# A change to a kernel

A Trainium2 kernel in raw Bass. Each change is traced through the code before it is run; then its result is given, and at the end why.

## The inputs

The reference program's inputs, by name, type and shape:

~~~text
x: float32 [4, 512, 256]
ctx_1024: float32 [4, 1601, 256]
mask_Bx1xSxS2_if1: int32 [4, 1, 512, 1601]
L0_attn_W_qkv: float32 [256, 768]
L0_attn_b_qkv: float32 [768]
L0_attn_ln_w: float32 [256]
L0_attn_ln_b: float32 [256]
L0_xattn_Wq: float32 [256, 256]
L0_xattn_Wk: float32 [256, 256]
L0_xattn_Wv: float32 [256, 256]
L0_xattn_Wo: float32 [256, 256]
L0_xattn_bo: float32 [256]
L0_ffn_router_w: float32 [64, 256]
L0_ffn_correction_bias: float32 [64]
L0_ffn_up_w: float32 [64, 256, 128]
L0_ffn_down_w: float32 [64, 128, 256]
L0_ffn_shared_up_w: float32 [256, 512]
L0_ffn_shared_down_w: float32 [512, 256]
~~~

## The kernel

This version passes the check below. Parts that the changes do not touch are left out, as marked.

~~~python
import concourse.bass as bass
from concourse import mybir
from contextlib import ExitStack
F32, BF16, I32 = mybir.dt.float32, mybir.dt.bfloat16, mybir.dt.int32
F32R = mybir.dt.float32r
ALU, ACT, AX = mybir.AluOpType, mybir.ActivationFunctionType, mybir.AxisListType
P = 128
B, T, D = 4, 512, 256
S2 = 1601
H, HD = 16, 16
SPAN = 64
E, I_MOE, I_SHARED = 64, 128, 512
EXPERTS = E + I_SHARED // I_MOE
G, TOPK_GROUP, K_TOP = 8, 4, 8
ROUTE_SCALE = 2.5
EPS = 1e-5
# ... lines 17 to 19 left out
TT = T // P
NT = B * TT
# ... lines 22 to 24 left out
GH = 4
# ... lines 26 to 57 left out
MAX_SPAN = [(0, 11), (0, 11), (1, 11), (0, 13)]
def semaphores(ctx, nc, names):
    return {n: ctx.enter_context(nc.semaphore(n)) for n in names.split()}
def as_range(sems):
    numbers = sorted(s.num for s in sems)
    assert numbers == list(range(numbers[0], numbers[0] + len(numbers)))
    return range(numbers[0], numbers[-1] + 1)
def decoder_layer(nc, x, xT, ctxT, mask, w_qkv, b_qkv, ln_w, ln_b, wqT, wkT, wvT, woT, bo,
                  router_wT, correction, up_w, down_w, out):
# ... lines 67 to 81 stand in the diff
            return ctx.enter_context(nc.sbuf_tensor(name, shape, dt))
        band = sb("band", [P, 2 * P])
        w_qkv_sb = sb("w_qkv_sb", [P, DC, 3 * D])
        wq_sb = sb("wq_sb", [P, DC, D])
# ... lines 86 to 121 left out
        stats = sb("stats", [P, TT, 6])
        mv = sb("mv", [P, TT, 2])
        ve = sb("ve", [P, TT])
        rstd = sb("rstd", [P, TT])
        mx = sb("mx", [P, 4, TT * GH])
        m_two = sb("m_two", [P, 2, TT * GH])
        m_full = sb("m_full", [P, TT * GH])
        m_rest = sb("m_rest", [P, TT * GH])
# ... lines 130 to 136 stand in the diff
            ctx, nc,
            "s_x s_ctx s_mask s_bias s_step s_qk_sb s_v_sb s_band_sb s_u s_rest s_first s_second s_third "
            "s_var s_rstd s_normed s_summed s_x1 s_x1T_sb s_vx_sb s_flag s_dve s_store0 s_store1 s_store2 s_kl0 s_kl1 s_kl2 "
            "s_max s_max_taken s_mp s_mT s_mr s_st s_exp s_pv s_oTs "
            "s_tr s_on s_tr2 s_onT s_y s_residual s_x2 s_next")
        S = per_batch
        s_store = [S["s_store0"], S["s_store1"], S["s_store2"]]
        s_kl = [S["s_kl0"], S["s_kl1"], S["s_kl2"]]
        class Link:
            def __init__(self, dve):
                self.dve, self.n = dve, 0
            def __call__(self, ins):
                self.n += 1
                ins.then_inc(S["s_dve"], 1)
                self.dve.wait_ge(S["s_dve"], self.n)
        def norm_stats(link, dve, src):
            for t in range(TT):
                nc.vector.bn_stats(stats[:, t, :], src[:, t, :]).then_inc(S["s_dve"], 1)
                link.n += 1
            dve.wait_ge(S["s_dve"], link.n)
            for t in range(TT):
                nc.vector.bn_aggr(mv[:, t, :], stats[:, t, :]).then_inc(S["s_dve"], 1)
                link.n += 1
            dve.wait_ge(S["s_dve"], link.n)
            nc.vector.tensor_scalar(ve[:], mv[:, :, 1], EPS, None, ALU.add).then_inc(S["s_var"], 1)
        def norm_apply(link, dve, count, src, dst):
            dve.wait_ge(S["s_rstd"], count)
            for t in range(TT):
                nc.vector.tensor_scalar(dst[:, t, :], src[:, t, :], mv[:, t, 0:1], rstd[:, t:t + 1],
                                        ALU.subtract, ALU.mult).then_inc(S["s_dve"], 1)
                link.n += 1
            dve.wait_ge(S["s_dve"], link.n)
        def rsqrt(pool, n):
            pool.wait_ge(S["s_var"], n + 1)
            nc.gpsimd.tensor_tensor(rstd[:], ve[:], power[:], ALU.pow).then_inc(S["s_rstd"], 1)
        def pool_residual(pool):
            pool.wait_ge(S["s_normed"], 1)
            nc.gpsimd.tensor_tensor(u_sb[:], u_sb[:], bcast_rows(lnw_sb[:], TT), ALU.mult).then_inc(S["s_summed"], 1)
            pool.wait_ge(S["s_summed"], 1)
            nc.gpsimd.tensor_tensor(u_sb[:], u_sb[:], bcast_rows(lnb_sb[:], TT), ALU.add).then_inc(S["s_summed"], 1)
            pool.wait_ge(S["s_summed"], 2)
            nc.gpsimd.tensor_tensor(u_sb[:], u_sb[:], x_sb[:], ALU.add).then_inc(S["s_summed"], 1)
        def bcast_rows(ap, n):
            return ap.rearrange("p (a d) -> p a d", a=1).to_broadcast([P, n, ap.shape[1]])
        def taken(n):
# ... lines 182 to 185 left out
        def pe_step(pe, n, banks):
            kind, i = STEPS[n][:2]
            bk = banks[n % len(banks)]
            if n >= len(banks):
                pe.wait_ge(*taken(n - len(banks)))
            if kind == "qk":
                if i == 0:
                    pe.wait_ge(S["s_x"], 32)
# ... lines 194 to 220 left out
            elif kind == "piece":
# ... lines 222 to 226 left out
                weight, source = (wq_sb, x1T_sb) if is_q else (wk_sb, ctx_sb)
# ... lines 228 to 277 left out
        def pool_mask(pool, t):
            pool.wait_ge(S["s_mask"], 16 * (t + 1))
            nc.gpsimd.tensor_scalar(bias_next[:, t, :], mask_sb[:], 0.0, MASKED,
                                    ALU.is_equal, ALU.mult).then_inc(S["s_bias"], 1)
        def dve_step(dve, link, n, banks):
            kind, i = STEPS[n][:2]
            bk = banks[n % len(banks)]
            if kind == "v":
                dve.wait_ge(S["s_step"], n + 1)
                nc.vector.tensor_tensor(v_sb[:, 2 * i:2 * i + 2, :], ps[:, bk, :].rearrange("p (t d) -> p t d", d=D),
                                        bcast_rows(v_bias[:], 2), ALU.add).then_inc(S["s_v_sb"], 1)
# ... lines 289 to 323 left out
        def load_ctx(sp, row):
            sp.dma_start(ctx_sb[:], ctxT[row, :].rearrange("(c p) n -> p c n", p=P)).then_inc(S["s_ctx"], 16)
        def load_mask(sp, mask_row, t):
            if t:
                sp.wait_ge(S["s_bias"], t)
            sp.dma_start(mask_sb[:], mask[mask_row(t), :]).then_inc(S["s_mask"], 16)
# ... lines 330 to 344 left out
        def pe_max(pe, n, slot):
            part, j, t = n % 4, n // 4 % GH, n // 16 % TT
# ... lines 347 to 353 left out
        def dve_max(dve, n, terms):
            part, j, t = n % 4, n // 4 % GH, n // 16 % TT
            c0, w = MAX_CHUNKS[part]
            dve.wait_ge(S["s_max"], n + 1)
            nc.vector.tensor_tensor_reduce(
                out=ps[:, n % MAX_BANKS, 0:w], in0=ps[:, n % MAX_BANKS, 0:w], in1=terms[:, t, c0:c0 + w], scale=1.0, scalar=LOWEST,
                op0=ALU.add, op1=ALU.max, accum_out=mx[:, part, t * GH + j:t * GH + j + 1]).then_inc(S["s_max_taken"], 1)
# ... lines 361 to 383 left out
        def attend(batch, row, mask_row, ctx_row, next_batch, stored, zero_rows, following):
            score_banks = SCORE_BANKS + ([] if following else STEP_BANKS)
            groups_max = NG if following else NG - 1
            def chunk_range(g, k):
                first, last = MAX_SPAN[g]
# ... lines 389 to 392 left out
            with nc.Block(no_gpsimd_drain=True) as block:
                @block.sync
                def _(sp):
# ... lines 396 to 401 left out
                    def group(g):
                        before = SLOT.index(SLOT[g])
                        sp.wait_ge(S["s_st"], GH * KT * (before + 1))
# ... lines 405 to 418 left out
                def _(pe):
                    def score_tile(n, masked):
# ... lines 421 to 431 left out
                        last.then_inc(S["s_st"], 1)
# ... lines 433 to 470 left out
                @block.scalar
                def _(act):
                    def take_outputs(g):
# ... lines 474 to 481 stand in the diff
                            if g < NG - 1 and k == MAX_SPAN[g][1] + 1:
                                act_max_rows(act, g + 1, SLOT[g + 1])
                            for j in range(GH):
                                n = i * GH + j
                                act.wait_ge(S["s_st"], n + 1)
# ... lines 487 to 540 left out
        def hand_over_residual(pool):
            nc.gpsimd.tensor_tensor(x1_sb[:], x1_next[:], bcast_rows(bo_sb[:], TT), ALU.add).then_inc(S["s_next"], 1)
# ... lines 543 to 545 left out
        def project(row, next_batch, following):
            with nc.Block(no_gpsimd_drain=True) as block:
                @block.sync
                def _(sp):
# ... lines 550 to 553 left out
                    sp.dma_start(x2_dram[row, :].rearrange("(t p) d -> p t d", p=P), x2_sb).then_inc(s_x2_out, 16)
                    if following:
                        sp.wait_ge(s_kl[1], 32 * 2)
# ... lines 557 to 563 stand in the diff
                        for g in range(NG):
                            last = nc.tensor.transpose(ps[:, t, g * P:(g + 1) * P], oT_sb[:, g, t * P:(t + 1) * P], ident[:])
                        last.then_inc(S["s_tr"], 1)
# ... lines 567 to 592 left out
                def _(dve):
# ... lines 594 to 597 left out
                    for t in range(TT):
# ... lines 599 to 601 left out
                        nc.vector.tensor_tensor(on_sb[:, t, :].rearrange("p (h d) -> p h d", h=H), heads[:, :, 0:HD],
                                                rsum[:, t, :].rearrange("p (h a) -> p h a", a=1).to_broadcast([P, H, HD]),
                                                ALU.mult).then_inc(S["s_on"], 1)
                    for t in range(TT):
                        dve.wait_ge(S["s_y"], t + 1)
                        nc.vector.tensor_tensor(u_sb[:, t, :], ps[:, t, 0:D], x1_sb[:, t, :], ALU.add).then_inc(S["s_residual"], 1)
# ... lines 608 to 610 left out
                    nc.vector.engine_nop().then_inc(S["s_x2"], 1)
        with nc.Block(no_gpsimd_drain=True) as block:
            @block.sync
            def _(sp):
# ... lines 615 to 619 left out
                for dst, src in ((v_bias, b_qkv[2 * D:3 * D]), (lnw_sb, ln_w), (lnb_sb, ln_b), (bo_sb, bo)):
                    sp.dma_start(dst[:], src.rearrange("(a n) -> a n", a=1).to_broadcast([P, D])).then_inc(s_weights, 16)
                load_ctx(sp, slice(0, D))
                sp.sem_inc(s_x2_out, 16)
                sp.wait_ge(s_weights, 16 * 10)
            @block.gpsimd
            def _(pool):
# ... lines 627 to 632 stand in the diff
                nc.gpsimd.affine_select(out=band[:], in_=band[:], compare_op=ALU.is_ge, fill=0.0,
                                        base=0, pattern=[[1, 2 * P]], channel_multiplier=-1).then_inc(s_const, 1)
                pool.wait_ge(s_const, 1)
                nc.gpsimd.affine_select(out=band[:], in_=band[:], compare_op=ALU.is_ge, fill=0.0,
                                        base=SPAN - 1, pattern=[[-1, 2 * P]], channel_multiplier=1).then_inc(s_const, 1)
                pool.wait_ge(s_const, 2)
            @block.vector
            def _(dve):
                nc.vector.memset(v_aug[:, :, :, HD:HD + 1], 1.0).then_inc(s_ones, 1)
                nc.vector.memset(k_flat[ROWS:ROWS + MROWS, :].bitcast(F32), TWO_ONES).then_inc(s_ones, 1)
# ... lines 643 to 649 stand in the diff
            @block.sync
            def _(sp):
                def mask_row(t):
                    return slice(t * P, (t + 1) * P)
# ... lines 654 to 666 left out
            def _(pe):
# ... lines 668 to 670 left out
                for n in range(GROUP_CHUNKS):
                    pe_max(pe, n, 0)
                pe_max_rows(pe, 1)
# ... lines 674 to 679 stand in the diff
                        act_second(act, n - 1)
                act.wait_ge(S["s_vx_sb"], -(-KT // 2))
                hand_over(act)
# ... lines 683 to 713 left out
        with nc.Fori(0, B - 1) as b:
            attend(bass.ds(b, 1), bass.ds(b * T + T, T), lambda t: bass.ds(b * T + (T + t * P), P),
                   bass.ds(b * D + D, D), bass.ds(b + 1, 1), b * 16 + 16, bass.ds(b * ZERO_ROWS, ZERO_ROWS), following=True)
            project(bass.ds(b * T, T), bass.ds(b + 1, 1), following=True)
            nc.all_engine_barrier(sems_to_clear=as_range(per_batch.values()))
        attend(slice(B - 1, B), None, None, None, None, 16 * B, None, following=False)
        project(slice((B - 1) * T, B * T), None, following=False)
# ... lines 721 to 748 stand in the diff
        power = sb("power_m", [P, 4])
        scores = sb("scores", [P, NT, E])
        sfc = sb("sfc", [P, NT, E])
        work = sb("work", [P, NT, E])
        work2 = sb("work2", [P, NT, E])
        sel = sfc[:].rearrange("p t e -> p (t e)").bitcast(BF16)[:, 0:NT * E].rearrange("p (t e) -> p t e", e=E)
        before = sfc[:].rearrange("p t e -> p (t e)").bitcast(BF16)[:, NT * E:].rearrange("p (t e) -> p t e", e=E)
        m1 = sb("m1", [P, NT * G])
        m2 = sb("m2", [P, NT * G])
        cnt = sb("cnt", [P, NT * G])
# ... lines 759 to 767 stand in the diff
        steps_i = sb("steps_i", [P, NT], I32)
        block_i = sb("block_i", [P, 2], I32)
        block_f = sb("block_f", [P, 2])
        blocks = sb("blocks", [P, E])
# ... lines 772 to 793 stand in the diff
            return ap.rearrange("p (n a) -> p n a", a=1).to_broadcast([P, ap.shape[1], k])
        def each_tile(ap):
# ... lines 796 to 803 stand in the diff
                for q in range(B):
                    sp.dma_start(x2[:, q * TT:(q + 1) * TT, :],
                                 x2_dram[q * T:(q + 1) * T, :].rearrange("(t p) d -> p t d", p=P)).then_inc(S[f"r_x{q}"], 16)
                sp.dma_start(router_sb[:], router_wT.rearrange("(c p) n -> p c n", p=P)).then_inc(S["r_load"], 16)
                sp.dma_start(corr_sb[:], correction.rearrange("(a n) -> a n", a=1).to_broadcast([P, E])).then_inc(S["r_load"], 16)
                def load_experts(to, first, count, sem):
                    for c in range(DC):
                        sp.dma_start(w_all[:, to:to + count, c * P:(c + 1) * P],
                                     up_w[first:first + count, c * P:(c + 1) * P, :].rearrange("e p i -> p e i")).then_inc(sem, 16)
                    sp.dma_start(w_all[:, to:to + count, D:2 * D],
                                 down_w[first:first + count].rearrange("e i d -> i e d")).then_inc(sem, 16)
                load_experts(SH0, E, SHARED, S["m_wsh"])
                for e in range(0, SH0, 4):
# ... lines 817 to 843 stand in the diff
                    sp.dma_start(out_v[:, 4 * q:4 * q + 4, :], acc[:, 4 * q:4 * q + 4, :]).then_inc(S["m_store"], 16)
                sp.wait_ge(S["m_store"], 64)
            @block.tensor
            def _(pe):
                for t in range(NT):
                    if t % TT == 0:
                        pe.wait_ge(S[f"r_x{t // TT}"], 16)
                    if t >= 4:
                        pe.wait_ge(S["r_xTs"], t - 3)
                    for c in range(DC):
                        last = nc.tensor.transpose(ps[:, 4 + t % 4, c * P:(c + 1) * P], x2[:, t, c * P:(c + 1) * P], ident[:])
                    last.then_inc(S["r_xT"], 1)
                pe.wait_ge(S["r_load"], 32)
                for q in range(4):
                    pe.wait_ge(S["r_xTs"], 4 * q + 4)
# ... lines 859 to 861 left out
                    last.then_inc(S["r_logitT"], 1)
                for q in range(4):
                    pe.wait_ge(S["r_logitTs"], q + 1)
# ... lines 865 to 867 left out
                last.then_inc(S["r_logit"], 1)
                def shared_up(q):
                    for s in range(SHARED):
                        n = SHARED * q + s
                        if n >= 2:
                            pe.wait_ge(S["m_sr"], n - 1)
# ... lines 874 to 876 left out
                        last.then_inc(S["m_su"], 1)
                def shared_down(q):
                    pe.wait_ge(S["m_sq"], SHARED * (q + 1))
                    for v in range(2):
                        m = 2 * q + v
                        if m >= 2:
                            pe.wait_ge(S["m_sy"], m - 1)
# ... lines 884 to 888 left out
                        last.then_inc(S["m_sd"], 1)
                pe.wait_ge(S["m_wsh"], 48)
# ... lines 891 to 895 left out
                pe.wait_ge(S["r_sel"], 1)
                pe.wait_ge(S["r_sconst"], 2)
# ... lines 898 to 901 left out
                nc.tensor.matmul(ps[:, 4, 0:E], ones_sq[:], whole[:], start=True, stop=True).then_inc(S["r_rank"], 1)
                shared_up(3)
                shared_down(2)
                pe.wait_ge(S["r_expert"], 1)
                for h in range(2):
# ... lines 907 to 912 stand in the diff
                        pe.wait_ge(S["m_xT"], p - 1)
                    for u in range(2):
                        for c in range(DC):
                            last = nc.tensor.transpose(ps[:, p % 2, (2 * u + c) * P:(2 * u + c + 1) * P],
                                                       x_in[:, p % XRING, u, c * P:(c + 1) * P], ident[:])
                    last.then_inc(S["m_T"], 1)
                def up(p, at):
                    pe.wait_ge(S["m_xT"], p + 1)
                    if p >= 2:
                        pe.wait_ge(S["m_R"], p - 1)
# ... lines 923 to 926 left out
                    last.then_inc(S["m_U"], 1)
                def turn_hidden(p):
                    pe.wait_ge(S["m_R"], p + 1)
                    if p >= 2:
                        pe.wait_ge(S["m_Q"], p - 1)
                    for u in range(2):
                        last = nc.tensor.transpose(ps[:, 4 + p % 2, u * P:(u + 1) * P], rb[:, p % 2, u * P:(u + 1) * P], ident[:])
                    last.then_inc(S["m_Th"], 1)
                def down(p, at):
                    pe.wait_ge(S["m_Q"], p + 1)
                    if p >= 2:
                        pe.wait_ge(S["m_Y"], p - 1)
                    for u in range(2):
# ... lines 940 to 946 stand in the diff
                for i in range(PAIRS + 3):
                    if i < PAIRS:
                        turn(i)
                    if 1 <= i <= PAIRS:
# ... lines 951 to 962 left out
            def _(act):
                for t in range(NT):
                    act.wait_ge(S["r_xT"], t + 1)
                    nc.scalar.copy(x2T[:, :, t * P:(t + 1) * P],
                                   ps[:, 4 + t % 4, 0:D].rearrange("p (c q) -> p c q", c=DC)).then_inc(S["r_xTs"], 1)
                for q in range(4):
                    act.wait_ge(S["r_logitT"], q + 1)
                    nc.scalar.copy(logitT[:, q * 512:(q + 1) * 512], ps[0:E, q, :]).then_inc(S["r_logitTs"], 1)
                act.wait_ge(S["r_logit"], 1)
                nc.scalar.activation(work[:].rearrange("p t e -> p (t e)"), ps[:, 4:6, :].rearrange("p a b -> p (a b)"),
                                     ACT.Exp, scale=-1.0).then_inc(S["r_exp"], 1)
                def shared_relu(q):
                    if q >= 2:
                        act.wait_ge(S["m_sd"], 2 * (q - 1))
                    for s in range(SHARED):
                        n = SHARED * q + s
                        act.wait_ge(S["m_su"], n + 1)
                        nc.scalar.activation(h_shared[:, q % 2, s, :], ps[:, n % 2, :], ACT.Relu).then_inc(S["m_sr"], 1)
                def shared_take(q):
                    for v in range(2):
                        m = 2 * q + v
                        act.wait_ge(S["m_sd"], m + 1)
                        if m >= 2:
                            act.wait_ge(s_ss[m % 2], 16 * (m // 2))
                        nc.scalar.copy(y_shared[:, m % 2, :, :].rearrange("p t d -> p (t d)"), ps[:, 2 + v, :]).then_inc(S["m_sy"], 1)
# ... lines 988 to 995 left out
                for i in range(PAIRS + 2):
                    if i < PAIRS:
                        act.wait_ge(S["m_T"], i + 1)
                        if i >= 2:
                            act.wait_ge(S["m_U"], i - 1)
                        nc.scalar.copy(xTb[:, i % 2, :], ps[:, i % 2, :]).then_inc(S["m_xT"], 1)
                    if i >= 2:
                        p = i - 2
                        act.wait_ge(S["m_Th"], p + 1)
                        if p >= 2:
                            act.wait_ge(S["m_D"], p - 1)
                        nc.scalar.activation(hTb[:, p % 2, :], ps[:, 4 + p % 2, 0:2 * P], ACT.Square).then_inc(S["m_Q"], 1)
            @block.gpsimd
# ... lines 1009 to 1021 stand in the diff
                        n = SHARED * q + s
                        pool.wait_ge(S["m_sr"], n + 1)
# ... lines 1024 to 1047 stand in the diff
                def link(ins):
                    n[0] += 1
# ... lines 1050 to 1060 stand in the diff
                link(nc.vector.reciprocal(scores[:], work[:]))
                link(nc.vector.tensor_tensor(sfc[:], scores[:], each_tile(corr_sb[:]), ALU.add))
                link(nc.vector.tensor_reduce(m1[:], by_group(sfc), AX.X, ALU.max))
                link(nc.vector.tensor_tensor(by_group(work), by_group(sfc), over(m1[:], E // G), ALU.is_equal))
# ... lines 1065 to 1082 left out
                for t in range(NT):
                    n[0] += 1
                    nc.vector.max(top8[:, t, :], work[:, t, :]).then_inc(S["r_dve"], 1)
                dve.wait_ge(S["r_dve"], n[0])
                for t in range(NT):
                    n[0] += 1
                    nc.vector.match_replace(work2[:, t, :], top8[:, t, :], work[:, t, :], LOWEST).then_inc(S["r_dve"], 1)
                dve.wait_ge(S["r_dve"], n[0])
                link(nc.vector.tensor_scalar(sel, work2[:], LOWEST / 2, None, ALU.is_lt))
                link(nc.vector.memset(before[:, 0, :], 0.0))
                for t in range(1, NT):
                    link(nc.vector.tensor_tensor(before[:, t, :], before[:, t - 1, :], sel[:, t - 1, :], ALU.add))
                nc.vector.tensor_tensor(whole[:], before[:, NT - 1, :], sel[:, NT - 1, :], ALU.add).then_inc(S["r_sel"], 1)
                link(nc.vector.tensor_tensor(work2[:], sel, scores[:], ALU.mult))
# ... lines 1097 to 1103 stand in the diff
                                             steps[:].rearrange("p (a t) -> p a t", a=1).to_broadcast([P, E, NT]), ALU.is_gt))
                link(nc.vector.tensor_reduce(blocks[:], fits, AX.X, ALU.add))
                link(nc.vector.tensor_tensor_scan(ends[:], ones_e[:], blocks[:], 0.0, ALU.mult, ALU.add))
                link(nc.vector.tensor_tensor(base[:], ends[:], blocks[:], ALU.subtract))
                link(nc.vector.tensor_scalar(base[:], base[:], float(P), 1.0, ALU.mult, ALU.add))
                link(nc.vector.tensor_tensor(work[:], ps[:, 6:8, :].rearrange("p a (t e) -> p (a t) e", e=E), each_tile(base[:]), ALU.add))
                link(nc.vector.tensor_tensor(work[:], work[:], sel, ALU.mult))
                for t in range(NT):
                    n[0] += 1
# ... lines 1113 to 1131 stand in the diff
                            dve.wait_ge(S["m_Th"], p - 1)
                        nc.vector.tensor_scalar(rb[:, p % 2, :], ps[:, 2 + p % 2, 0:2 * P], 0.0, None, ALU.max).then_inc(S["m_R"], 1)
# ... lines 1134 to 1172 stand in the diff
           L0_ffn_correction_bias, L0_ffn_up_w, L0_ffn_down_w, L0_ffn_shared_up_w, L0_ffn_shared_down_w):
    import numpy as np
    import concourse.bacc as bacc
# ... lines 1176 to 1181 left out
    given = {
# ... lines 1183 to 1202 left out
~~~

## The check

Each version is built for the chip and then run in the instruction-level simulator with its race detector on. The run must end, and the outputs must be finite and agree with the reference within bounds. A version can fail by a data race, a semaphore race, a deadlock, NaN or inf, wrong values, a read of memory that it has not written, or a refusal by the build. The simulator fills memory that was never written with NaN and refuses most reads of bytes that still belong to an earlier tile. The race detector takes semaphore waits and drains, with what follows from them, as order. Queue order serves between TensorE's matmuls and transposes, except in the row-tile case below; on another engine it does not order a compute instruction's write after an earlier compute instruction's read, whatever the distance. It also counts as data races, when nothing orders them, two engines on one PSUM bank and 32-partition quadrant, reads included; two matmuls from different row tiles of one tiling mode into one bank and quadrant; and two Pool instructions in which different Q7 cores both read or both write the same 16 partitions, the cores being counted from each operand's start partition. A wait on an engine's compute instruction covers its earlier compute instructions. Most reads of SBUF or PSUM bytes last written under another tensor's name are refused, padding included.

## Change 1, to the kernel above

~~~diff
--- before.py
+++ after.py
@@ -67,15 +67,16 @@
     k_dram = nc.dram_tensor("k_dram", (B, ROWS, H, S2), BF16).ap()
     q_dram = nc.dram_tensor("q_dram", (B, ROWS, H, T), BF16).ap()
     x2_dram = nc.dram_tensor("x2_dram", (B * T, D), F32).ap()
-    xs_dram = nc.dram_tensor("xs_dram", (BLOCKS * P, D), F32).ap()
+    xs_dram = nc.dram_tensor("xs_dram", (BLOCKS * P, ROW), F32).ap()
+    sums = [nc.dram_tensor(f"sum{a}_dram", (B * T + P, D), F32).ap() for a in range(SUMS)]
     with ExitStack() as ctx:
         ident = ctx.enter_context(nc.sbuf_tensor("ident", [P, P], F32))
         ident_bf = ctx.enter_context(nc.sbuf_tensor("ident_bf", [P, P], BF16))
         ps = ctx.enter_context(nc.psum_tensor("ps", [P, 8, 512], F32))
-        attention(nc, ident, ident_bf, ps, k_dram, q_dram, x2_dram, xs_dram, x, xT, ctxT, mask,
+        attention(nc, ident, ident_bf, ps, k_dram, q_dram, x2_dram, xs_dram, sums, x, xT, ctxT, mask,
                   w_qkv, b_qkv, ln_w, ln_b, wqT, wkT, wvT, woT, bo)
-        mixture(nc, x2_dram, xs_dram, ident, ps, router_wT, correction, up_w, down_w, out)
-def attention(nc, ident, ident_bf, ps, k_dram, q_dram, x2_dram, xs_dram, x, xT, ctxT, mask,
+        mixture(nc, x2_dram, xs_dram, sums, ident, ps, router_wT, correction, up_w, down_w, out)
+def attention(nc, ident, ident_bf, ps, k_dram, q_dram, x2_dram, xs_dram, sums, x, xT, ctxT, mask,
               w_qkv, b_qkv, ln_w, ln_b, wqT, wkT, wvT, woT, bo):
     with ExitStack() as ctx:
         def sb(name, shape, dt=F32):
@@ -130,7 +131,7 @@
         m_parts = sb("m_parts", [P, TT * GH, MROWS], BF16)
         rsum = sb("rsum", [P, TT, H])
         lowest_sum = sb("lowest_sum", [1, 1])
-        zeros = sb("zeros", [P, D])
+        no_row = sb("no_row", [P, ROW])
         once = semaphores(ctx, nc, "s_weights s_ident0 s_ident s_const s_ones s_x2_out s_zeroed")
         s_weights, s_ident0, s_ident, s_const, s_ones, s_x2_out, s_zeroed = once.values()
         per_batch = semaphores(
@@ -474,8 +475,8 @@
                         act.wait_ge(S["s_pv"], (g + 1) * KT)
                         nc.scalar.copy(oT_sb[:, g, :], ps[:, OUT_BANK, :]).then_inc(S["s_oTs"], 1)
                     if following:
-                        act.dma_start(xs_dram[zero_rows, :].rearrange("(p n) d -> p n d", p=P),
-                                      zeros[:].rearrange("p (a d) -> p a d", a=1).to_broadcast([P, ZERO_ROWS // P, D])).then_inc(s_zeroed, 16)
+                        act.dma_start(xs_dram[zero_rows, :].rearrange("(n p) d -> p n d", p=P),
+                                      no_row[:].rearrange("p (a d) -> p a d", a=1).to_broadcast([P, ZERO_ROWS // P, ROW])).then_inc(s_zeroed, 16)
                     for g in range(NG):
                         for k in range(KT):
                             i = g * KT + k
@@ -557,7 +558,7 @@
                         sp.wait_ge(s_kl[2], 32)
                     else:
                         sp.wait_ge(s_x2_out, 16 * (B + 1))
-                        sp.wait_ge(s_zeroed, 16 * (B - 1))
+                        sp.wait_ge(s_zeroed, 16 * (B - 1 + SUMS))
                 @block.tensor
                 def _(pe):
                     for t in range(TT):
@@ -627,6 +628,7 @@
                 nc.gpsimd.memset(ident[:], 0.0).then_inc(s_ident0, 1)
                 nc.gpsimd.memset(band[:], 1.0 / (D * SPAN) ** 0.5).then_inc(s_ident0, 1)
                 nc.gpsimd.memset(power[:], -0.5).then_inc(s_ident0, 1)
+                nc.gpsimd.iota(no_row[:, ID:ROW].bitcast(I32), pattern=[[0, ROW - ID]], base=B * T, channel_multiplier=1).then_inc(s_ident0, 1)
                 pool.wait_ge(s_ident0, 2)
                 nc.gpsimd.affine_select(out=ident[:], in_=ident[:], compare_op=ALU.not_equal, fill=1.0,
                                         base=0, pattern=[[-1, P]], channel_multiplier=1).then_inc(s_ident, 1)
@@ -643,7 +645,7 @@
                 dve.wait_ge(s_ident, 1)
                 nc.vector.tensor_copy(ident_bf[:], ident[:]).then_inc(s_ones, 1)
                 nc.vector.memset(ones_bf[:], 1.0).then_inc(s_ones, 1)
-                nc.vector.memset(zeros[:], 0.0).then_inc(s_ones, 1)
+                nc.vector.memset(no_row[:, 0:ID], 0.0).then_inc(s_ones, 1)
                 nc.vector.memset(ps[:, OUT_BANK, :], 0.0).then_inc(s_ones, 1)
                 dve.wait_ge(s_ones, 6)
         with nc.Block(no_gpsimd_drain=True) as block:
@@ -674,6 +676,12 @@
                 pe_step(pe, len(STEPS) - 1, FIRST_BANKS)
             @block.scalar
             def _(act):
+                act.wait_ge(s_ones, 6)
+                act.wait_ge(s_ident0, 4)
+                for a in range(SUMS):
+                    first = NT if a < 2 else 0
+                    act.dma_start(sums[a][first * P:, :].rearrange("(n p) d -> p n d", p=P),
+                                  no_row[:, 0:D].rearrange("p (a d) -> p a d", a=1).to_broadcast([P, NT + 1 - first, D])).then_inc(s_zeroed, 16)
                 for n in range(len(STEPS)):
                     act_step(act, n, FIRST_BANKS)
                     if n and STEPS[n - 1][0] == "piece":
@@ -721,28 +729,28 @@
 DVE_NORM = 3 * TT
 DVE_PREPARE = 2 * DVE_NORM + 1
 DVE_ATTEND = 5 * NG
-def mixture(nc, x2_dram, xs_dram, ident, ps, router_wT, correction, up_w, down_w, out):
-    ys_dram = nc.dram_tensor("ys_dram", (BLOCKS * P, D), F32).ap()
-    shared_dram = nc.dram_tensor("shared_dram", (NT * P, D), F32).ap()
+def mixture(nc, x2_dram, xs_dram, sums, ident, ps, router_wT, correction, up_w, down_w, out):
     with ExitStack() as ctx:
         def sb(name, shape, dt=F32):
             return ctx.enter_context(nc.sbuf_tensor(name, shape, dt))
         w_flat = sb("w_flat", [P, E * 2 * D])
         w_all = w_flat[:].rearrange("p (e n) -> p e n", e=E)
-        x2 = sb("x2", [P, NT, D])
+        rows = sb("rows", [P, NT, ROW])
+        x2 = rows[:, :, 0:D]
+        given = rows[:, :, D:ID]
         early = sb("early", [P, 2 * NT * D])
         x2T = early[:, 0:NT * D].rearrange("p (c n) -> p c n", c=DC)
         h_shared = early[:, NT * D:].rearrange("p (b s n) -> p b s n", b=2, s=SHARED)
         logitT = early[0:E, NT * D:NT * D + NT * P]
-        x_in = early[:, 0:2048].rearrange("p (b u d) -> p b u d", b=XRING, u=2)
-        xTb = early[:, 2048:3072].rearrange("p (b n) -> p b n", b=2)
-        rb = early[:, 3072:3584].rearrange("p (b n) -> p b n", b=2)
-        hTb = early[:, 3584:4096].rearrange("p (b n) -> p b n", b=2)
-        yb = early[:, 4096:5632].rearrange("p (b u d) -> p b u d", b=YRING, u=2)
+        x_in = rows[:].rearrange("p (b u) d -> p b u d", u=2)
+        xTb = early[:, 0:1024].rearrange("p (b n) -> p b n", b=2)
+        rb = early[:, 1024:1536].rearrange("p (b n) -> p b n", b=2)
+        hTb = early[:, 1536:2048].rearrange("p (b n) -> p b n", b=2)
+        yb = early[:, 2048:2048 + YRING * 2 * D].rearrange("p (b u d) -> p b u d", b=YRING, u=2)
+        acc = early[:, NT * D:2 * NT * D].rearrange("p (t d) -> p t d", t=NT)
         w_shared = w_all[:, SH0:SH0 + SHARED, :]
         y_shared = w_flat[:, (SH0 + SHARED) * 2 * D:].rearrange("p (b t d) -> p b t d", b=2, t=2)
-        yg = w_flat[:, 0:2 * K_TOP * D].rearrange("p (b k d) -> p b k d", b=2, k=K_TOP)
-        acc = w_flat[:, 2 * K_TOP * D:2 * K_TOP * D + NT * D].rearrange("p (t d) -> p t d", t=NT)
+        part = w_flat[:, 0:SUMS * NT * D].rearrange("p (a t d) -> p a t d", a=SUMS, t=NT)
         router_sb = sb("router_sb", [P, DC, E])
         corr_sb = sb("corr_sb", [P, E])
         lower = sb("lower", [P, G, G])
@@ -759,9 +767,15 @@
         top8 = sb("top8", [P, NT, K_TOP])
         total = sb("total", [P, NT])
         idx = sb("idx", [P, NT, K_TOP], I32)
-        weight8 = sb("weight8", [P, NT, K_TOP])
+        taken = work[:, 0:4, :].rearrange("p (a u) e -> p a u e", u=2)
+        weight = sb("weight", [P, BLOCKS])
+        of_block = sb("of_block", [P, BLOCKS])
+        columns_i = sb("columns_i", [P, E], I32)
+        columns = sb("columns", [P, E])
+        expert_row = scores[0:1, 2:6, :].rearrange("p a e -> p (a e)")
+        ones_row = sb("ones_row", [1, P])
         strict = sb("strict", [P, P], BF16)
-        strict_f = sb("strict_f", [P, P])
+        strict_f = work2[:, 0:2, :].rearrange("p a e -> p (a e)")
         ones_sq = sb("ones_sq", [P, P], BF16)
         whole = sb("whole", [P, E], BF16)
         steps = sb("steps", [P, NT])
@@ -772,22 +786,24 @@
         ones_e = sb("ones_e", [P, E])
         ends = sb("ends", [P, E])
         base = sb("base", [P, E])
-        le = sb("le", [P, 2, E])
+        le = scores[:, 0:2, :]
         expert = sb("expert", [P, 2])
         offsets = sb("offsets", [1, 2 * P], I32)
         stats = sb("stats_m", [P, NT, 6])
         mv = sb("mv_m", [P, NT, 2])
         ve = sb("ve_m", [P, NT])
         rstd = sb("rstd_m", [P, NT])
-        S = semaphores(ctx, nc, "r_x0 r_x1 r_x2 r_x3 r_load r_const0 r_const r_sconst r_xT r_xTs r_logitT r_logitTs r_logit r_exp r_dve "
-                                "r_sel r_rank r_idx r_expert r_expertT r_offsets r_weights8 "
-                                "m_wsh m_w m_wlast m_su m_sr m_sq m_sd m_sy m_ss0 m_ss1 m_scatter "
-                                "m_x0 m_x1 m_x2 m_x3 m_T m_xT m_U m_R m_Th m_Q m_D m_Y m_st0 m_st1 m_st2 "
-                                "m_acc m_g0 m_g1 m_comb m_var m_rstd m_final m_store")
-        s_x = [S[f"m_x{b}"] for b in range(XRING)]
-        s_st = [S[f"m_st{b}"] for b in range(YRING)]
+        S = semaphores(ctx, nc, "r_x0 r_x1 r_x2 r_x3 r_id r_load r_const0 r_const r_sconst r_xT r_xTs r_logitT r_logitTs r_logit r_exp r_dve "
+                                "r_sel r_rank r_idx r_given r_expert r_expertT r_offsets r_of_block r_table "
+                                "m_wsh m_w m_wlast m_su m_sr m_sq m_sd m_sy m_ss0 m_ss1 m_x2 m_scatter "
+                                "m_in0 m_in1 m_in2 m_in3 m_in4 m_in5 m_in6 m_in7 m_T m_xT m_U m_R m_Th m_Q m_D m_weight m_Y "
+                                "m_sum0 m_sum1 m_sum2 m_sum3 m_part0 m_part1 m_part2 m_part3 m_half m_var m_rstd m_final m_store")
+        s_x = [S[f"m_in{b}"] for b in range(XRING)]
+        s_sum = [S[f"m_sum{a}"] for a in range(SUMS)]
         s_ss = [S["m_ss0"], S["m_ss1"]]
-        s_g = [S["m_g0"], S["m_g1"]]
+        s_part = [S[f"m_part{q}"] for q in range(4)]
+        def summed(engine, n):
+            engine.wait_ge(s_sum[n % SUMS], 16 * (n // SUMS + 1))
         def by_group(ap):
             return ap[:].rearrange("p t (g e) -> p (t g) e", g=G)
         def over(ap, k):
@@ -796,8 +812,6 @@
             return ap.rearrange("p (a e) -> p a e", a=1).to_broadcast([P, NT, ap.shape[1]])
         def pair_rows(dram, p):
             return dram[2 * P * p:2 * P * (p + 1), :].rearrange("(u q) d -> q u d", q=P)
-        def stores_of(ring, b):
-            return len(range(b, PAIRS, ring))
         with nc.Block(no_gpsimd_drain=True) as block:
             @block.sync
             def _(sp):
@@ -817,27 +831,28 @@
                     load_experts(e, e, min(4, SH0 - e), S["m_w"])
                 for m in range(NT // 2):
                     sp.wait_ge(S["m_sy"], m + 1)
-                    sp.dma_start(pair_rows(shared_dram, m), y_shared[:, m % 2, :, :]).then_inc(s_ss[m % 2], 16)
+                    sp.dma_start(pair_rows(sums[0], m), y_shared[:, m % 2, :, :]).then_inc(s_ss[m % 2], 16)
                 for b in range(2):
                     sp.wait_ge(s_ss[b], 16 * (NT // 4))
                 sp.wait_ge(S["m_sd"], NT // 2)
                 load_experts(SH0, SH0, E - SH0, S["m_wlast"])
-                def load_pair(p):
+                for q in range(B):
+                    sp.wait_ge(S[f"r_x{q}"], 16)
+                    sp.dma_start(sums[1][q * T:(q + 1) * T, :].rearrange("(t p) d -> p t d", p=P),
+                                 x2[:, q * TT:(q + 1) * TT, :]).then_inc(S["m_x2"], 16)
+                sp.wait_ge(S["m_x2"], 64)
+                sp.wait_ge(S["m_scatter"], 16 * NT * K_TOP)
+                for p in range(PAIRS):
                     if p >= XRING:
-                        sp.wait_ge(S["m_T"], p - XRING + 1)
+                        summed(sp, 2 * (p - XRING))
+                        summed(sp, 2 * (p - XRING) + 1)
                     sp.dma_start(x_in[:, p % XRING, :, :], pair_rows(xs_dram, p)).then_inc(s_x[p % XRING], 16)
-                def store_pair(p):
-                    sp.wait_ge(S["m_Y"], p + 1)
-                    sp.dma_start(pair_rows(ys_dram, p), yb[:, p % YRING, :, :]).then_inc(s_st[p % YRING], 16)
-                sp.wait_ge(S["m_scatter"], 16 * NT * K_TOP)
-                for p in range(XRING):
-                    load_pair(p)
-                for i in range(PAIRS + 3):
-                    if i + XRING < PAIRS:
-                        load_pair(i + XRING)
-                    if i >= 3:
-                        store_pair(i - 3)
-                sp.dma_start(acc, shared_dram.rearrange("(t p) d -> p t d", p=P)).then_inc(S["m_acc"], 16)
+                for n in range(BLOCKS - SUMS, BLOCKS):
+                    summed(sp, n)
+                for q in range(4):
+                    for a in range(SUMS):
+                        sp.dma_start(part[:, a, 4 * q:4 * q + 4, :],
+                                     sums[a][q * T:(q + 1) * T, :].rearrange("(t p) d -> p t d", p=P)).then_inc(s_part[q], 16)
                 out_v = out.rearrange("(t p) d -> p t d", p=P)
                 for q in range(4):
                     sp.wait_ge(S["m_final"], 4 * q + 4)
@@ -907,6 +922,8 @@
                     last = nc.tensor.transpose(ps[0:1, 5, h * P:(h + 1) * P], expert[:, h:h + 1], ident[:])
                 last.then_inc(S["r_expertT"], 1)
                 shared_down(3)
+                pe.wait_ge(S["r_offsets"], 2)
+                nc.tensor.matmul(ps[:, 4, 0:BLOCKS], ones_row[:], expert_row[:, 0:BLOCKS], start=True, stop=True).then_inc(S["r_of_block"], 1)
                 def turn(p):
                     pe.wait_ge(s_x[p % XRING], 16 * (p // XRING + 1))
                     if p >= 2:
@@ -940,7 +957,7 @@
                         last = nc.tensor.matmul(ps[:, 6 + p % 2, u * D:(u + 1) * D], hTb[:, p % 2, u * P:(u + 1) * P],
                                                 w_flat[:, bass.ds(at[2 * p + u] + D, D)], start=True, stop=True)
                     last.then_inc(S["m_D"], 1)
-                pe.wait_ge(S["r_offsets"], 1)
+                pe.wait_ge(S["r_table"], 1)
                 pe.wait_ge(S["m_w"], 48 * (-(-SH0 // 4)))
                 pe.wait_ge(S["m_wlast"], 48)
                 at = {}
@@ -1009,13 +1026,15 @@
             def _(pool):
                 nc.gpsimd.memset(lower[:], 1.0).then_inc(S["r_const0"], 1)
                 nc.gpsimd.memset(power[:], -0.5).then_inc(S["r_const0"], 1)
-                nc.gpsimd.memset(strict_f[:], 1.0).then_inc(S["r_const0"], 1)
+                nc.gpsimd.memset(strict_f, 1.0).then_inc(S["r_const0"], 1)
                 nc.gpsimd.iota(block_i[:], pattern=[[P, 2]], base=0, channel_multiplier=1).then_inc(S["r_const0"], 1)
                 nc.gpsimd.iota(steps_i[:], pattern=[[P, NT]], base=0, channel_multiplier=0).then_inc(S["r_const0"], 1)
-                pool.wait_ge(S["r_const0"], 5)
+                nc.gpsimd.iota(columns_i[:], pattern=[[2 * D, E]], base=0, channel_multiplier=0).then_inc(S["r_const0"], 1)
+                nc.gpsimd.iota(rows[:, :, ID:ROW].bitcast(I32), pattern=[[P, NT], [0, ROW - ID]], base=0, channel_multiplier=1).then_inc(S["r_id"], 1)
+                pool.wait_ge(S["r_const0"], 6)
                 nc.gpsimd.affine_select(out=lower[:], in_=lower[:], compare_op=ALU.is_gt, fill=0.0,
                                         base=0, pattern=[[1, G], [-1, G]], channel_multiplier=0).then_inc(S["r_const"], 1)
-                nc.gpsimd.affine_select(out=strict_f[:], in_=strict_f[:], compare_op=ALU.is_gt, fill=0.0,
+                nc.gpsimd.affine_select(out=strict_f, in_=strict_f, compare_op=ALU.is_gt, fill=0.0,
                                         base=0, pattern=[[1, P]], channel_multiplier=-1).then_inc(S["r_const"], 1)
                 for q in range(4):
                     for s in range(SHARED):
@@ -1024,24 +1043,30 @@
                         nc.gpsimd.tensor_tensor(h_shared[:, q % 2, s, :], h_shared[:, q % 2, s, :], h_shared[:, q % 2, s, :],
                                                 ALU.mult).then_inc(S["m_sq"], 1)
                 pool.wait_ge(S["r_idx"], 1)
+                pool.wait_ge(S["r_given"], 1)
+                pool.wait_ge(S["r_id"], 1)
                 for t in range(NT):
                     for k in range(K_TOP):
                         nc.gpsimd.indirect_dma_start(out=xs_dram, out_offset=bass.IndirectOffsetOnAxis(ap=idx[:, t, k:k + 1], axis=0),
-                                                     in_=x2[:, t, :], in_offset=None).then_inc(S["m_scatter"], 16)
-                for b in range(YRING):
-                    pool.wait_ge(s_st[b], 16 * stores_of(YRING, b))
-                def finish(q):
+                                                     in_=rows[:, t, :], in_offset=None).then_inc(S["m_scatter"], 16)
+                for b in range(2):
+                    pool.wait_ge(s_ss[b], 16 * (NT // 4))
+                pool.wait_ge(S["m_x2"], 64)
+                for n in range(BLOCKS):
+                    p, u = n // 2, n % 2
+                    pool.wait_ge(S["m_Y"], n + 1)
+                    if n >= SUMS:
+                        summed(pool, n - SUMS)
+                    nc.gpsimd.indirect_dma_start(out=sums[n % SUMS],
+                                                 out_offset=bass.IndirectOffsetOnAxis(ap=x_in[:, p % XRING, u, ID:ID + 1].bitcast(I32), axis=0),
+                                                 in_=yb[:, p % YRING, u, :], in_offset=None,
+                                                 compute_op=ALU.add).then_inc(s_sum[n % SUMS], 16)
+                for q in range(4):
+                    pool.wait_ge(s_part[q], 16 * SUMS)
+                    nc.gpsimd.tensor_tensor(part[:, 2, 4 * q:4 * q + 4, :], part[:, 2, 4 * q:4 * q + 4, :],
+                                            part[:, 3, 4 * q:4 * q + 4, :], ALU.add).then_inc(S["m_half"], 1)
                     pool.wait_ge(S["m_var"], q + 1)
                     nc.gpsimd.tensor_tensor(rstd[:, 4 * q:4 * q + 4], ve[:, 4 * q:4 * q + 4], power[:], ALU.pow).then_inc(S["m_rstd"], 1)
-                for t in range(NT):
-                    if t >= 2:
-                        pool.wait_ge(S["m_comb"], t - 1)
-                    for k in range(K_TOP):
-                        nc.gpsimd.indirect_dma_start(out=yg[:, t % 2, k, :], out_offset=None, in_=ys_dram,
-                                                     in_offset=bass.IndirectOffsetOnAxis(ap=idx[:, t, k:k + 1], axis=0)).then_inc(s_g[t % 2], 16)
-                    if t >= 5 and t % 4 == 1:
-                        finish((t - 5) // 4)
-                finish(3)
             @block.vector
             def _(dve):
                 n = [0]
@@ -1050,11 +1075,13 @@
                     ins.then_inc(S["r_dve"], 1)
                     dve.wait_ge(S["r_dve"], n[0])
                 dve.wait_ge(S["r_const"], 2)
-                nc.vector.tensor_copy(strict[:], strict_f[:]).then_inc(S["r_sconst"], 1)
+                nc.vector.tensor_copy(strict[:], strict_f).then_inc(S["r_sconst"], 1)
                 nc.vector.memset(ones_sq[:], 1.0).then_inc(S["r_sconst"], 1)
                 link(nc.vector.memset(ones_e[:], 1.0))
                 link(nc.vector.tensor_copy(block_f[:], block_i[:]))
                 link(nc.vector.tensor_copy(steps[:], steps_i[:]))
+                link(nc.vector.tensor_copy(columns[:], columns_i[:]))
+                link(nc.vector.memset(ones_row[:], 1.0))
                 dve.wait_ge(S["r_load"], 32)
                 dve.wait_ge(S["r_exp"], 1)
                 link(nc.vector.tensor_scalar(work[:], work[:], 1.0, None, ALU.add))
@@ -1097,7 +1124,10 @@
                 link(nc.vector.tensor_reduce(total[:], work2[:], AX.X, ALU.add))
                 link(nc.vector.tensor_scalar(total[:], total[:], 1e-20, None, ALU.add))
                 link(nc.vector.reciprocal(total[:], total[:]))
-                link(nc.vector.tensor_tensor(work2[:], work2[:], over(total[:], E), ALU.mult))
+                link(nc.vector.tensor_scalar(total[:], total[:], ROUTE_SCALE, None, ALU.mult))
+                for q in range(B):
+                    dve.wait_ge(S[f"r_x{q}"], 16)
+                nc.vector.tensor_tensor(given, work2[:], over(total[:], E), ALU.mult).then_inc(S["r_given"], 1)
                 dve.wait_ge(S["r_rank"], 1)
                 fits = scores[:].rearrange("p t e -> p (t e)").rearrange("p (e t) -> p e t", t=NT)
                 link(nc.vector.tensor_tensor(fits, over(ps[:, 4, 0:E], NT),
@@ -1113,19 +1143,27 @@
                     nc.vector.max(top8[:, t, :], work[:, t, :]).then_inc(S["r_dve"], 1)
                 dve.wait_ge(S["r_dve"], n[0])
                 nc.vector.tensor_scalar(idx[:], top8[:], -1.0, None, ALU.add).then_inc(S["r_idx"], 1)
-                link(nc.vector.tensor_tensor(le[:], ends[:].rearrange("p (a e) -> p a e", a=1).to_broadcast([P, 2, E]),
+                link(nc.vector.tensor_tensor(le, ends[:].rearrange("p (a e) -> p a e", a=1).to_broadcast([P, 2, E]),
                                              over(block_f[:], E), ALU.is_le))
-                link(nc.vector.tensor_reduce(expert[:], le[:], AX.X, ALU.add))
+                link(nc.vector.tensor_reduce(expert[:], le, AX.X, ALU.add))
                 nc.vector.tensor_scalar(expert[:], expert[:], E - 1.0, 2.0 * D, ALU.min, ALU.mult).then_inc(S["r_expert"], 1)
                 dve.wait_ge(S["r_expertT"], 1)
                 nc.vector.tensor_copy(offsets[:], ps[0:1, 5, 0:2 * P]).then_inc(S["r_offsets"], 1)
-                for k in range(K_TOP):
-                    link(nc.vector.tensor_tensor(scores[:], work[:], top8[:, :, k:k + 1].to_broadcast([P, NT, E]), ALU.is_equal))
-                    link(nc.vector.tensor_tensor(scores[:], scores[:], work2[:], ALU.mult))
-                    link(nc.vector.tensor_reduce(weight8[:, :, k], scores[:], AX.X, ALU.add))
-                link(nc.vector.tensor_scalar(weight8[:], weight8[:], ROUTE_SCALE, None, ALU.mult))
-                for i in range(1, PAIRS + 3):
-                    if i <= PAIRS:
+                nc.vector.tensor_copy(expert_row, ps[0:1, 5, 0:2 * P]).then_inc(S["r_offsets"], 1)
+                dve.wait_ge(S["r_of_block"], 1)
+                nc.vector.tensor_copy(of_block[:], ps[:, 4, 0:BLOCKS]).then_inc(S["r_table"], 1)
+                dve.wait_ge(S["r_table"], 1)
+                for i in range(PAIRS + 3):
+                    if i < PAIRS:
+                        dve.wait_ge(s_x[i % XRING], 16 * (i // XRING + 1))
+                        if i >= 2:
+                            dve.wait_ge(S["m_weight"], 2 * i - 2)
+                        for u in range(2):
+                            b = 2 * i + u
+                            nc.vector.scalar_tensor_tensor(out=taken[:, i % 2, u, :], in0=columns[:], scalar=of_block[:, b:b + 1],
+                                                           in1=x_in[:, i % XRING, u, D:ID], op0=ALU.is_equal, op1=ALU.mult,
+                                                           accum_out=weight[:, b:b + 1]).then_inc(S["m_weight"], 1)
+                    if 1 <= i <= PAIRS:
                         p = i - 1
                         dve.wait_ge(S["m_U"], p + 1)
                         if p >= 2:
@@ -1134,39 +1172,40 @@
                     if i >= 3:
                         p = i - 3
                         dve.wait_ge(S["m_D"], p + 1)
-                        if p >= YRING:
-                            dve.wait_ge(s_st[p % YRING], 16 * (p // YRING))
-                        nc.vector.tensor_copy(yb[:, p % YRING, :, :].rearrange("p u d -> p (u d)"), ps[:, 6 + p % 2, :]).then_inc(S["m_Y"], 1)
-                def apply(q):
+                        dve.wait_ge(S["m_weight"], 2 * p + 2)
+                        for u in range(2):
+                            b = 2 * p + u
+                            if p >= YRING:
+                                summed(dve, b - 2 * YRING)
+                            nc.vector.tensor_scalar(yb[:, p % YRING, u, :], ps[:, 6 + p % 2, u * D:(u + 1) * D], weight[:, b:b + 1],
+                                                    None, ALU.mult).then_inc(S["m_Y"], 1)
+                for q in range(4):
+                    tiles = slice(4 * q, 4 * q + 4)
+                    dve.wait_ge(s_part[q], 16 * SUMS)
+                    link(nc.vector.tensor_tensor(acc[:, tiles, :], part[:, 0, tiles, :], part[:, 1, tiles, :], ALU.add))
+                    dve.wait_ge(S["m_half"], q + 1)
+                    link(nc.vector.tensor_tensor(acc[:, tiles, :], acc[:, tiles, :], part[:, 2, tiles, :], ALU.add))
+                    for t in range(4 * q, 4 * q + 4):
+                        n[0] += 1
+                        nc.vector.bn_stats(stats[:, t, :], acc[:, t, :]).then_inc(S["r_dve"], 1)
+                    dve.wait_ge(S["r_dve"], n[0])
+                    for t in range(4 * q, 4 * q + 4):
+                        n[0] += 1
+                        nc.vector.bn_aggr(mv[:, t, :], stats[:, t, :]).then_inc(S["r_dve"], 1)
+                    dve.wait_ge(S["r_dve"], n[0])
+                    nc.vector.tensor_scalar(ve[:, tiles], mv[:, tiles, 1], EPS, None, ALU.add).then_inc(S["m_var"], 1)
                     dve.wait_ge(S["m_rstd"], q + 1)
                     for t in range(4 * q, 4 * q + 4):
-                        nc.vector.tensor_scalar(acc[:, t, :], x2[:, t, :], mv[:, t, 0:1], rstd[:, t:t + 1],
+                        nc.vector.tensor_scalar(acc[:, t, :], acc[:, t, :], mv[:, t, 0:1], rstd[:, t:t + 1],
                                                 ALU.subtract, ALU.mult).then_inc(S["m_final"], 1)
-                dve.wait_ge(S["m_acc"], 16)
-                for t in range(NT):
-                    link(nc.vector.tensor_tensor(x2[:, t, :], x2[:, t, :], acc[:, t, :], ALU.add))
-                    dve.wait_ge(s_g[t % 2], 16 * K_TOP * (t // 2 + 1))
-                    for k in range(K_TOP):
-                        n[0] += 1
-                        ins = nc.vector.scalar_tensor_tensor(out=x2[:, t, :], in0=yg[:, t % 2, k, :], scalar=weight8[:, t, k:k + 1],
-                                                             in1=x2[:, t, :], op0=ALU.mult, op1=ALU.add)
-                        ins.then_inc(S["r_dve"], 1)
-                        dve.wait_ge(S["r_dve"], n[0])
-                    link(nc.vector.bn_stats(stats[:, t, :], x2[:, t, :]))
-                    nc.vector.engine_nop().then_inc(S["m_comb"], 1)
-                    link(nc.vector.bn_aggr(mv[:, t, :], stats[:, t, :]))
-                    if t % 4 == 3:
-                        q = t // 4
-                        nc.vector.tensor_scalar(ve[:, 4 * q:4 * q + 4], mv[:, 4 * q:4 * q + 4, 1], EPS, None, ALU.add).then_inc(S["m_var"], 1)
-                    if t >= 5 and t % 4 == 1:
-                        apply((t - 5) // 4)
-                apply(3)
 SHARED = I_SHARED // I_MOE
 BLOCKS = 192
 assert BLOCKS >= NT * K_TOP + E - 1 and BLOCKS % 2 == 0
 PAIRS = BLOCKS // 2
 ZERO_ROWS = BLOCKS * P // (B - 1)
-XRING, YRING = 4, 3
+XRING, YRING, SUMS = 8, 3, 4
+ID = D + E
+ROW = ID + 4
 SH0 = E - SHARED - 2
 def kernel(x, ctx_1024, mask_Bx1xSxS2_if1, L0_attn_W_qkv, L0_attn_b_qkv, L0_attn_ln_w, L0_attn_ln_b,
            L0_xattn_Wq, L0_xattn_Wk, L0_xattn_Wv, L0_xattn_Wo, L0_xattn_bo, L0_ffn_router_w,
~~~

### Trace

1. Hunks in order.
- 67: `xs_dram` widens to ROW = 256+64+4 = 324; four `sums` tensors of 2176 rows are added.
- 130: `no_row` replaces `zeros`.
- 474: the fill of `xs_dram` uses "(n p)".
- 557: the `s_zeroed` wait becomes 16*(3+4) = 112.
- 627, 643: iota and memset of `no_row`.
- 674: Activation queue DMAs fill `sums`.
- 721, 759, 772: `rows`, `x_in`, `early` views, `part`, `acc`, `taken`, `strict_f`, `le`, semaphores.
- 817: SP stores to `sums`, loads pairs, loads `part`.
- 907: `ones_row` matmul into bank 4.
- 940: PE waits `r_table`.
- 1009, 1024: Pool iotas, scatter, accumulating scatter, half sum.
- 1050 to 1134: DVE `given`, `of_block`, `weight`, per-block `m_Y`, final norm.
- 1134 also sets XRING 8, SUMS 4.

2. Space in the mixture, bytes per partition: w_flat 131072, rows 16*324*4 = 20736, early 32768, and scores, sfc, work, work2 16384, for 200960. ident and ident_bf add 768. The small tensors are router 512, corr 256, lower 256, m1/m2/cnt 1536, total 64, top8 512, idx 512, weight 768, of_block 768, columns twice 512, ones_row 512, strict, ones_sq and whole 640, steps twice 128, block_i and block_f padded 64, blocks 256, ones_e, ends and base 768, expert 32, offsets 1024, stats, mv, ve and rstd 640, power 32. They total 9792. The sum is 211520 against about 208 KiB. It fits by about 1300.

3. Are the initial bytes in place? `no_row[:, 0:ID]` gets zeros (sixth count of `s_ones` includes it) and `ID:ROW` gets 2048+p; ACT waits `s_ones` 6 and `s_ident0` 4. For a<2 the fill covers rows 2048..2175 (n = 1), for a≥2 all 17 tiles. SP waits for the full 112, so sharing a semaphore does no harm.

4. Can one accumulating scatter name a row twice? The skill page "DMA: Bandwidth & Descriptors" says repeated indices in one scatter lose additions. Unused row p of any block holds 2048+p, distinct over p, because "(n p)" puts partition p at row p of each block. A token appears once per expert. Indices are unique. Between DMAs on one sum, `summed(pool, n - SUMS)` waits for the full count: n = 4 waits s_sum0 at 16, n = 191 waits s_sum3 at 752. The base values are covered by `s_ss` 64 and `m_x2` 64.

5. `rows` as the ring: `x_in` overwrites it only after `m_x2` 64 and `m_scatter` 2048. PE's early transposes precede `r_logit`, hence `r_idx`, hence the scatter. Slot reuse: pair 8 waits blocks 0 and 1, and those DMAs follow `m_Y`, which follows DVE's read and PE's read through `m_D`. Pool reads the index without waiting for `s_x`, but its `m_Y` wait follows DVE's `dve.wait_ge(s_x[i % XRING], ...)`. Ordered.

6. Aliases in scratch. `strict_f` in work2 is copied before links that precede match_replace. `le` and `expert_row` lie in scores after `fits` has been reduced under a link. `taken` in work follows the waited max; its slot at trip i waits `m_weight` 2i-2, the end of pair i-2. `yb` ends at 2048+1536 = 3584, inside the dead x2T part; `acc` sits on the dead h_shared.

7. The bank 4 matmul: K = 1, [1,128] by [1,192], both fp32. PE waits `r_offsets` 2, behind DVE's read of rank in `fits`. DVE copies it and raises `r_table`, and PE waits for that before the loop. Values such as 63*512 are exact. No conflict.

8. Progress. DVE at i = 8 needs load 8, which needs blocks 0 and 1 summed; their `m_Y` comes at DVE trip 3. At p = 3, `summed(dve, b - 6)` needs block 0, already handed to Pool. No cycle appears.

9. `m_Y` changes meaning. Formerly one increment per pair; now the loop `for u in range(2)` gives two: block 2p+u yields count 2p+u+1. Who waits on it? Pool uses n+1 and is right. PE's `down` still has
`if p >= 2: pe.wait_ge(S["m_Y"], p - 1)`.
No hunk touches this line. Evacuation of pair p-2 is complete only at count 2(p-1). For p = 2 the wait is 1, though count 2 is needed; for p = 50 it is 49, met at pair 24 instead of 48; for p = 95 it is 94, met at pair 46, where pair 93 needs 188.

10. Does another chain order DVE's read of `ps[:, 6 + p % 2, ...]` before PE's write? `down(p)` waits `m_Q` p+1, from ACT's Square of p, after `m_Th` p+1, after `m_R` p+1. DVE raises `m_R` p+1 in its trip p+1, and reads pair p-2 later in that same trip. So this chain alone stops one step short. The body order of PE's loop is left out; if `turn_hidden(i - 2)` comes before `down(i - 3)`, then PE has also waited `m_R` p+2 in DVE trip p+2, which covers the read for middle pairs.

11. The last pair has no such cover. Take p = 95, at i = 98: no pair 96 exists to give an `m_R`. The latest `m_R` is 96, raised in DVE trip 96, and DVE's two reads of pair 93 from bank 6 + 93%2 = 7 follow it, preceded by `summed(dve, 180)` and `summed(dve, 181)`, which wait on DMAs. `down(95)` writes bank 6 + 95%2 = 7 on all partitions. Its `m_Y` wait of 94 is long satisfied. ACT's `m_D` wait at that point names PE work only. Nothing orders the read with the write. If the hidden order is the opposite, the fault only appears at more pairs.

12. Remaining places. At the tail `part` loads after all sums, thus after the last weight read; `m_half` and `m_var` counts match for q = 0..3. The added `accum_out` on `scalar_tensor_tensor` is expected to sum over the 64 columns; the Trainium skill does not say which reduction it takes. That would be a value matter behind the race.

13. Weighing: the stale `m_Y` threshold leaves DVE reads of PSUM bank 7 (pair 93) unordered with PE's matmuls of pair 95, and it holds for whichever hidden order. The skill page "PSUM — Partial Sum Buffer" treats engines on one bank and quadrant as needing a semaphore. Wrong sums could follow, but the race should be reported first. The forecast is a data race.

Verdict before the run: it fails with a data race (chance of passing: 5 in 100).

### Result

The version failed with a data race.

~~~text
PsumBankConflict: PSUM bank conflict (core 0): PE WRITE(ps) and the earlier DVE READ(ps) both use PSUM bank 7, partitions 0-31, and nothing orders them: the earlier instruction is DVE instruction #3030 and engine PE is only synchronized with DVE instructions through #3028.
Prior Instruction I-21213 : DVE TensorScalarPtr wait:S[m_sum1]>=736 out=[dt.float32@early_set+2304:[[8192, 128], [1, 256]]] in=[dt.float32@ps_set+3840:[[4096, 128], [1, 256]], dt.float32@weight_set+187:[[192, 128], [1, 1]]] op0=AluOpType.mult reverse0=False op1=AluOpType.bypass reverse1=False apply_transpose=False is_tensor_scalar_addr=False is_scalar_tensor_tensor=False is_tensor_tensor_scan=False negate_second_output=False  update:S[m_Y]++1
Current Instruction I-17719 :  PE Matmult out=[dt.float32@ps_set+3584:[[4096, 128], [1, 256]]] in=[dt.float32@w_flat_set:R[PE_tmp_17717][[32768, 128], [1, 256]], dt.float32@early_set+1792:[[8192, 128], [1, 128]]] start_tensor_calc=True stop_tensor_calc=True tile_size=(128, 128) tile_position=(0, 0) 
~~~

## Trying a fix

Steps 9 to 11 found it: prior weight column 187 and `m_sum1` at 736 are DVE's second read of pair 93 in bank 7; PE's `hTb` offset 1792 is the first matmul of pair 95. `down` must wait for count 2(p-1), both blocks' evacuation.

~~~diff
--- before.py
+++ after.py
@@ -953,5 +953,5 @@
                     pe.wait_ge(S["m_Q"], p + 1)
                     if p >= 2:
-                        pe.wait_ge(S["m_Y"], p - 1)
+                        pe.wait_ge(S["m_Y"], 2 * p - 2)
                     for u in range(2):
                         last = nc.tensor.matmul(ps[:, 6 + p % 2, u * D:(u + 1) * D], hTb[:, p % 2, u * P:(u + 1) * P],
~~~

For p = 95 the wait becomes 188, reached only by block 187's read; every earlier pair is covered likewise. DVE reaches that count in trip p+1, which needs no result of `down(p)`, so no cycle appears. The other printed `m_Y` wait, Pool's n+1, already counts blocks. What remains is a fault the race hid, above all the reduction that `accum_out` takes or the final sums. A pass is likely. Chance of passing: 85 in 100.

The patched version passed the check.

The run confirms that a count of 188 before `down(95)` removes the conflict and that no second fault lay behind it in the simulator; the patched version was not run on a chip. The patch cures the fault. It gives up only the overlap that was the race, since `2 * p - 2` is the count at which pair p-2 is fully read, and it keeps the whole change.

## Why change 1 failed

A wait that alone is to hold a write back until a read is done must name a count that is reached only once that read is done. Before the change DVE raised `m_Y` once per pair, so `p - 1` was exactly the evacuation of pair p-2. The change raises it once per block, which is twice per pair, and leaves the wait in `down` as it was. The Trainium skill's page "PSUM — Partial Sum Buffer" adds that engines sharing a bank and quadrant need a semaphore. A chip would be exposed too: if the matmul and the read overlap in time, the chip raises `PSUM_COLLISION` and the read can return wrong data.

The trace in hindsight. The forecast was right. Steps 9 to 11 hold and decided it, and step 11 named the bank and both pairs.

Step 10 rested on the left-out order of PE's loop. The report's first conflict being at pair 95 makes the cover it supposed for middle pairs likely. Step 11 did not depend on that order.

Step 12 left open which reduction `accum_out` takes. The patched version keeps that line and agrees with the reference, so in the simulator `weight` comes out right; which reduction it takes is not shown by that, and the chip is not settled by that. The space total of 211520 bytes in step 2 is consistent with the build succeeding.

To carry over. When a change alters how many times a semaphore is incremented per item of work, recompute every wait on that semaphore, including those in functions the diff leaves alone. Test the last trips, where increments of later iterations no longer supply the missing order.
